# A change to a kernel

A Trainium2 kernel in raw Bass. Each change is traced through the code before it is run; then its result is given, and at the end why.

## The inputs

The reference program's inputs, by name, type and shape:

~~~text
x: float32 [16, 256, 256]
ctx_1024: float32 [16, 256, 256]
g_xattn: float32 [1]
g_ffn: float32 [1]
L0_xattn_Wq: float32 [256, 256]
L0_xattn_bq: float32 [256]
L0_xattn_Wk: float32 [256, 256]
L0_xattn_bk: float32 [256]
L0_xattn_Wv: float32 [256, 256]
L0_xattn_bv: float32 [256]
L0_xattn_Wo: float32 [256, 256]
L0_xattn_bo: float32 [256]
L0_ffn_W_r: float32 [256, 256]
L0_ffn_W_k: float32 [256, 256]
L0_ffn_W_v: float32 [256, 256]
L0_ffn_mu_r: float32 [256]
L0_ffn_mu_k: float32 [256]
~~~

## The kernel

This version passes the check below. Parts that the changes do not touch are left out, as marked.

~~~python
import concourse.bass as bass
from concourse import mybir
from contextlib import ExitStack
def flamingo_block(nc, x, ctx_t, g_xattn, g_ffn, w_q, b_q, w_k, b_k, w_v, b_v, w_o, b_o,
                   w_r, w_kf, w_vf, mu_r, mu_k, out):
    F32, F32R, BF16 = mybir.dt.float32, mybir.dt.float32r, mybir.dt.bfloat16
    ALU, ACT, AX = mybir.AluOpType, mybir.ActivationFunctionType, mybir.AxisListType
    SP, PE = mybir.EngineType.SP, mybir.EngineType.PE
    DVE, ACTE, POOL = mybir.EngineType.DVE, mybir.EngineType.Activation, mybir.EngineType.Pool
    B, T, D = x.shape
    H = 16
    DH = D // H
    HALF = 64
    P = 128
    C = T // P
    FC = D // P
    GH = 4
    G = H // GH
    BAND = P + HALF
    UNITS = G * C
    PAD = P // GH
    SHIFT = 4 * DH
    MASKED = -3.0e38
    EPS = 1e-5
    LOOP_FROM, LOOP_TO = 5, B - 1
    LAST = B + 3
    x_v = x.rearrange("b (c p) d -> b p c d", p=P)
    ctx_v = ctx_t.rearrange("b (f p) t -> b p f t", p=P)
    out_v = out.rearrange("b (c p) d -> b p c d", p=P)
    q_scratch = nc.dram_tensor("q_scratch", [2, 2, D, T], F32, kind="Internal").ap()
    k_scratch = nc.dram_tensor("k_scratch", [2, 2, D, T], F32, kind="Internal").ap()
    es = ExitStack()
    with es:
        def sb(name, shape, dt=F32):
            return es.enter_context(nc.sbuf_tensor(name, shape, dt))
        def pairs(name, shape, dt=F32):
            return [sb(f"{name}{i}", shape, dt) for i in range(2)]
        def sem(name):
            return es.enter_context(nc.semaphore(name))
        W = {"k": w_k, "v": w_v, "q": w_q, "o": w_o, "r": w_r, "kf": w_kf, "vf": w_vf}
        NAMES = list(W)
        w_hi = {n: sb(f"w_hi_{n}", [P, FC, D], F32R) for n in NAMES}
        w_lo = {n: sb(f"w_lo_{n}", [P, FC, D], F32R) for n in NAMES}
        cols = sb("cols", [P, 5, FC])
        bq_scaled = sb("bq_scaled", [P, FC])
        bo_row = sb("bo_row", [P, D])
        bo_gated = sb("bo_gated", [P, D])
        gates = sb("gates", [P, 2])
        gate = sb("gate", [P, 2])
        half_gate = sb("half_gate", [P, 1])
        ident = sb("ident", [P, P])
        ident_b = sb("ident_b", [P, P], BF16)
        mask_f = sb("mask_f", [P, C, 2, BAND])
        mask_b = sb("mask_b", [P, C, 2 * BAND], BF16)
        neg_half = sb("neg_half", [P, C])
        q_tail = sb("q_tail", [P - SHIFT, 1, T])
        k_tail = sb("k_tail", [P - SHIFT, 1, T])
        x_in = pairs("x_in", [P, C, D])
        ctx_in = pairs("ctx_in", [P, FC, T])
        stats1, mv1, rstd1 = sb("stats1", [P, C, 6]), sb("mv1", [P, C, 2]), sb("rstd1", [P, C])
        var1 = sb("var1", [P, C])
        xn = sb("xn", [P, C, D])
        xnt_hi, xnt_lo = sb("xnt_hi", [P, FC, T], F32R), sb("xnt_lo", [P, FC, T], F32R)
        ctx_hi, ctx_lo = sb("ctx_hi", [P, FC, T], F32R), sb("ctx_lo", [P, FC, T], F32R)
        q_parts = sb("q_parts", [P, 2, FC, T], F32R)
# ... lines 66 to 81 left out
        x2n = sb("x2n", [P, C, D])
        x2t = sb("x2t", [P, FC, T + 1])
        step = sb("step", [P, FC, T])
        mr, mk = sb("mr", [P, FC, T]), sb("mk", [P, FC, T])
        mr_hi, mr_lo = sb("mr_hi", [P, FC, T], F32R), sb("mr_lo", [P, FC, T], F32R)
        mk_hi, mk_lo = sb("mk_hi", [P, FC, T], F32R), sb("mk_lo", [P, FC, T], F32R)
        gate_r = sb("gate_r", [P, C, D])
        k_relu, k_sq = sb("k_relu", [P, FC, T]), sb("k_sq", [P, FC, T])
        ka_hi, ka_lo = sb("ka_hi", [P, FC, T], F32R), sb("ka_lo", [P, FC, T], F32R)
        y = sb("y", [P, C, D])
        result = sb("result", [P, C, D])
        w_raw = dict(zip(NAMES, (x_res, x_bias, x2[0], x2[1], mr, mk, k_sq)))
        ps_scores = es.enter_context(nc.psum_tensor("ps_scores", [P, 2, 512], F32))
        ps_probs = es.enter_context(nc.psum_tensor("ps_probs", [P, 2, 512], F32))
        ps_pv = es.enter_context(nc.psum_tensor("ps_pv", [P, 512], F32))
        bank_x = es.enter_context(nc.psum_tensor("bank_x", [P, 512], F32))
        bank_y = es.enter_context(nc.psum_tensor("bank_y", [P, 512], F32))
        bank_z = es.enter_context(nc.psum_tensor("bank_z", [P, 512], F32))
        weights_in, small_in = sem("weights_in"), sem("small_in")
        gates_done, ident_done, const_done = sem("gates_done"), sem("ident_done"), sem("const_done")
        w_scaled, w_hi_done, w_lo_done = sem("w_scaled"), sem("w_hi_done"), sem("w_lo_done")
        mask_done, bias_done, tails_set = sem("mask_done"), sem("bias_done"), sem("tails_set")
        dve_settled, pool_settled = sem("dve_settled"), sem("pool_settled")
        x_loaded, ctx_loaded, res_loaded = sem("x_loaded"), sem("ctx_loaded"), sem("res_loaded")
        q_spilled, k_spilled = sem("q_spilled"), sem("k_spilled")
        q_stacked, k_stacked, stored = sem("q_stacked"), sem("k_stacked"), sem("stored")
        max_placed = [sem(f"max_placed{g}") for g in range(G)]
        (stats1_done, mv1_done, var1_done, rstd1_done, xn_done, xnt_ready, xnt_hi_done,
         xnt_lo_done) = (sem(n) for n in ("stats1_done", "mv1_done", "var1_done", "rstd1_done",
                                          "xn_done", "xnt_ready", "xnt_hi_done", "xnt_lo_done"))
        ctx_hi_done, ctx_lo_done = sem("ctx_hi_done"), sem("ctx_lo_done")
        q_ready, q_hi_done, q_lo_done = sem("q_ready"), sem("q_hi_done"), sem("q_lo_done")
        k_ready, k_hi_done, k_lo_done = sem("k_ready"), sem("k_hi_done"), sem("k_lo_done")
        v_ready, v_done = sem("v_ready"), sem("v_done")
        scores_ready = [sem(f"scores_ready{u}") for u in range(UNITS)]
        max_done = [sem(f"max_done{u}") for u in range(UNITS)]
        maxt_ready = [sem(f"maxt_ready{g}") for g in range(G)]
# ... lines 119 to 140 left out
        def wait(eng, s, b, per_batch=1):
            if not isinstance(b, int):
                eng.wait_ge(s, b * per_batch + per_batch)
            elif b >= 0:
                eng.wait_ge(s, (min(b, B - 1) + 1) * per_batch)
        def settle(eng, s):
            eng.sem_inc(s, 1)
        def at(a, b):
            return a[b] if isinstance(b, int) else a[bass.ds(b, 1)].rearrange("o p c d -> (o p) c d")
        def run(eng, iteration):
            for i in range(LOOP_FROM):
                iteration(i, i % 2)
            with eng.Fori(LOOP_FROM, LOOP_TO - 1, 2) as i:
                iteration(i, LOOP_FROM % 2)
                iteration(i + 1, (LOOP_FROM + 1) % 2)
            for i in range(LOOP_TO, LAST):
                iteration(i, i % 2)
        def has(b):
            return not isinstance(b, int) or 0 <= b < B
        def probs_unit(i, slot):
            return (slot + UNITS // 2) % UNITS, (i - 1 if slot >= UNITS // 2 else i - 2)
        def pv_unit(i, slot):
            return probs_unit(i, slot - 1) if slot else probs_unit(i - 1, UNITS - 1)
        block = es.enter_context(nc.Block())
        @block.sync
        def _(sp):
            for n, col in enumerate((b_q, b_k, b_v, mu_r, mu_k)):
                sp.dma_start(cols[:, n, :], col).then_inc(small_in, 16)
            sp.dma_start(gates[:, 0:1], g_xattn.to_broadcast([P, 1])).then_inc(small_in, 16)
            sp.dma_start(gates[:, 1:2], g_ffn.to_broadcast([P, 1])).then_inc(small_in, 16)
            sp.dma_start(bo_row[:], b_o.to_broadcast([P, D])).then_inc(small_in, 16)
            def load_x(b, p):
                wait(sp, xn_done, b - 2)
                sp.dma_start(x_in[p][:], at(x_v, b)).then_inc(x_loaded, 16)
            def load_ctx(b, p):
                wait(sp, ctx_lo_done, b - 2)
                sp.dma_start(ctx_in[p][:], at(ctx_v, b)).then_inc(ctx_loaded, 16)
            load_x(0, 0)
            load_ctx(0, 0)
            for n in NAMES:
                sp.dma_start(w_raw[n][:], W[n].rearrange("(f p) d -> p f d", p=P)).then_inc(weights_in, 16)
            sp.wait_ge(const_done, 2)
            for stack, tail in ((q_stack, q_tail), (k_stack, k_tail)):
                for p in range(2):
                    sp.dma_start(stack[p][SHIFT:P, :, :].bitcast(F32),
                                 tail[:].to_broadcast([P - SHIFT, H, T])).then_inc(tails_set, 16)
            sp.wait_ge(tails_set, 64)
            def spill_k(b, p):
                wait(sp, k_lo_done, b)
                wait(sp, k_stacked, b - 2, 64)
                sp.dma_start(k_scratch[p].rearrange("s (f r) t -> r s f t", f=FC),
                             k_parts[:].bitcast(F32)).then_inc(k_spilled, 16)
            def stack_k(b, p):
                wait(sp, k_spilled, b, 16)
                wait(sp, shifted_ready[UNITS - 1], b - 2)
                for n, part in enumerate((0, 0, 1, 1)):
                    sp.dma_start(k_stack[p][DH * n:DH * n + DH, :, :].bitcast(F32),
                                 k_scratch[p, part].rearrange("(h d) t -> d h t", d=DH)
                                 ).then_inc(k_stacked, 16)
            def spill_q(b, p):
                wait(sp, q_lo_done, b)
                wait(sp, q_stacked, b - 2, 80)
                sp.dma_start(q_scratch[p].rearrange("s (f r) t -> r s f t", f=FC),
                             q_parts[:].bitcast(F32)).then_inc(q_spilled, 16)
            def stack_q(b, p):
                wait(sp, q_spilled, b, 16)
                wait(sp, shifted_ready[UNITS - 1], b - 2)
                for n, part in enumerate((0, 1, 0, 1)):
                    sp.dma_start(q_stack[p][DH * n:DH * n + DH, :, :].bitcast(F32),
                                 q_scratch[p, part].rearrange("(h d) t -> d h t", d=DH)
                                 ).then_inc(q_stacked, 16)
                sp.dma_start(q_stack[p][SHIFT:SHIFT + 2, :, :].bitcast(F32),
                             q_tail[0:2, :, :].to_broadcast([2, H, T])).then_inc(q_stacked, 16)
            def place_max(b, p, g):
                wait(sp, maxt_lo_done[g], b)
                for part in range(2):
                    sp.dma_start(q_stack[p][SHIFT + part:SHIFT + part + 1, GH * g:GH * g + GH, :]
                                 .rearrange("o h (c t) -> o (h c) t", c=C).bitcast(F32),
                                 neg_max[:, g, part, :].bitcast(F32)).then_inc(max_placed[g], 16)
            def load_res(b):
                wait(sp, bias_added, b - 1)
                sp.dma_start(x_res[:], at(x_v, b)).then_inc(res_loaded, 16)
            def store(b):
                wait(sp, result_done, b)
                sp.dma_start(at(out_v, b), result[:]).then_inc(stored, 16)
            def iteration(i, p):
                if isinstance(i, int) and i == 2:
                    sp.wait_ge(w_lo_done, len(NAMES))
                if has(i - 2):
                    place_max(i - 2, p, 3)
                if has(i + 1):
                    load_x(i + 1, 1 - p)
                if has(i - 2):
                    load_res(i - 2)
                if has(i - 1):
                    place_max(i - 1, 1 - p, 0)
                if has(i):
                    spill_k(i, p)
                if has(i - 1):
                    place_max(i - 1, 1 - p, 1)
                if has(i):
                    stack_k(i, p)
                    spill_q(i, p)
                    stack_q(i, p)
                if has(i + 1):
                    load_ctx(i + 1, 1 - p)
                if has(i - 1):
                    place_max(i - 1, 1 - p, 2)
                if has(i - 3):
                    store(i - 3)
            run(sp, iteration)
            sp.wait_ge(stored, 16 * B)
        @block.tensor
        def _(pe):
            def product(dst, lhs, rhs, n):
                terms = [(l, r, f) for l, r in ((0, 0), (1, 0), (0, 1)) for f in range(n)]
                for k, (l, r, f) in enumerate(terms):
                    last = nc.tensor.matmul(dst, lhs(l, f), rhs(r, f), start=(k == 0),
                                            stop=(k == len(terms) - 1))
                return last
            def natural(bank, acts, w):
                for c in range(C):
                    last = product(bank[:, c * D:(c + 1) * D],
                                   lambda l, f: acts[l][:, f, c * P:(c + 1) * P],
                                   lambda r, f: (w_hi, w_lo)[r][w][:, f, :], FC)
                return last
            def transposed(bank, acts, w):
                for o in range(FC):
                    last = product(bank[:, o * T:(o + 1) * T],
                                   lambda l, f: (w_hi, w_lo)[l][w][:, f, o * P:(o + 1) * P],
                                   lambda r, f: acts[r][:, f, :], FC)
                return last
            def transpose_tokens(bank, src):
                for f in range(FC):
                    for c in range(C):
                        last = nc.tensor.transpose(bank[:, f * T + c * P:f * T + (c + 1) * P],
                                                   src[:, c, f * P:(f + 1) * P], ident[:])
                return last
            def scores(b, p, u):
                g, c = divmod(u, C)
                if u == 0:
                    wait(pe, k_stacked, b, 64)
                    wait(pe, q_stacked, b, 80)
                    wait(pe, max_done[UNITS - 1], b - 1)
                else:
                    wait(pe, max_done[u - 1], b)
                for j in range(GH):
# ... lines 288 to 297 left out
            def shifted(b, p, u):
                g, c = divmod(u, C)
                wait(pe, max_placed[g], b, 32)
                if u == 0:
                    wait(pe, exp_done[UNITS - 1], b - 1)
                else:
                    wait(pe, exp_done[u - 1], b)
                for j in range(GH):
# ... lines 306 to 312 left out
            def max_transpose(b, p, g, bank):
                wait(pe, max_done[C * g + C - 1], b)
                nc.tensor.transpose(bank[0:GH * C, 0:P],
                                    row_max[p][:, g, :, :].rearrange("q h c -> q (h c)"),
                                    ident[:]).then_inc(maxt_ready[g], 1)
            def pv(b, p, u):
                g, c = divmod(u, C)
                wait(pe, band_done[u], b)
                if u == 0:
                    wait(pe, v_done, b)
                if c == 0:
                    if g:
                        wait(pe, pv_out[g - 1], b)
                    else:
                        wait(pe, pv_out[G - 1], b - 1)
                for j in range(GH):
                    last = nc.tensor.matmul(ps_pv[PAD * j:PAD * (j + 1), c * HALF:c * HALF + BAND],
                                            v_aug[p][:, c, GH * g + j, :], probs[u % 4][:, j, :],
                                            start=(c == 0), stop=(c == C - 1), skip_group_check=True,
                                            tile_position=(0, PAD * j))
                last.then_inc(pv_done[u], 1)
            def iteration(i, p):
                a, b1, b2, b3 = i, i - 1, i - 2, i - 3
                if isinstance(i, int) and i == 2:
                    pe.wait_ge(w_lo_done, len(NAMES))
                for slot in range(UNITS):
                    if has(b1):
                        scores(b1, 1 - p, slot)
                    u, bu = probs_unit(i, slot)
                    if has(bu):
                        shifted(bu, p if slot < UNITS // 2 else 1 - p, u)
                    if slot == 0 and has(b2):
                        wait(pe, att_lo_done, b2 - 1)
                        max_transpose(b2, p, 3, bank_y)
                    if slot == 0 and has(b1):
                        wait(pe, y_done, b3 - 1)
                        natural(bank_x, (ctx_hi, ctx_lo), "v").then_inc(v_ready, 1)
                    if slot == 1 and has(b3):
                        wait(pe, x2n_done, b3)
                        wait(pe, maxt_lo_done[3], b2)
                        transpose_tokens(bank_y, x2n).then_inc(x2t_ready, 1)
                    if slot == 2 and has(b1):
                        wait(pe, x2_done, b3)
                        max_transpose(b1, 1 - p, 0, bank_z)
                    if slot == 2 and has(a):
                        wait(pe, xn_done, a)
                        wait(pe, v_done, b1)
                        transpose_tokens(bank_x, xn).then_inc(xnt_ready, 1)
                    if slot == 3 and has(a):
                        wait(pe, ctx_lo_done, a)
                        wait(pe, xnt_lo_done, a)
                        transposed(bank_x, (ctx_hi, ctx_lo), "k").then_inc(k_ready, 1)
                    if slot == 4 and has(b1):
                        wait(pe, maxt_lo_done[0], b1)
                        max_transpose(b1, 1 - p, 1, bank_z)
                    if slot == 4 and has(b3):
                        wait(pe, mr_lo_done, b3)
                        wait(pe, x2t_done, b3)
                        natural(bank_y, (mr_hi, mr_lo), "r").then_inc(r_ready, 1)
                    if slot == 4 and has(a):
                        wait(pe, k_lo_done, a)
                        transposed(bank_x, (xnt_hi, xnt_lo), "q").then_inc(q_ready, 1)
                    if slot == 5 and has(b3):
                        wait(pe, mk_lo_done, b3)
                        wait(pe, q_lo_done, a)
                        transposed(bank_x, (mk_hi, mk_lo), "kf").then_inc(kf_ready, 1)
                    if slot == 5 and has(b2):
                        wait(pe, pv_out[G - 1], b2)
                        wait(pe, r_done, b3)
                        wait(pe, maxt_lo_done[1], b1)
                        for c, bank in enumerate((bank_y, bank_z)):
                            for g in range(G):
                                last = nc.tensor.transpose(bank[:, g * P:(g + 1) * P],
                                                           heads_t[:, g, c * P:(c + 1) * P], ident[:])
                            last.then_inc(heads_ready[c], 1)
                    if slot == 6 and has(b1):
                        wait(pe, k_relu_done, b3)
                        max_transpose(b1, 1 - p, 2, bank_x)
                    if slot == 6 and has(b2):
                        wait(pe, heads_done[1], b2)
                        transpose_tokens(bank_y, heads).then_inc(att_ready, 1)
                    if slot == 7 and has(b2):
                        wait(pe, att_lo_done, b2)
                        natural(bank_z, (att_hi, att_lo), "o").then_inc(o_ready, 1)
                    if slot == 7 and has(b3):
                        wait(pe, ka_lo_done, b3)
                        wait(pe, maxt_lo_done[2], b1)
                        natural(bank_x, (ka_hi, ka_lo), "vf").then_inc(vf_ready, 1)
                    u, bu = pv_unit(i, slot)
                    if has(bu):
                        pv(bu, p if slot <= UNITS // 2 else 1 - p, u)
            pe.wait_ge(ident_done, 3)
            pe.wait_ge(mask_done, 3)
            pe.wait_ge(tails_set, 64)
            pe.wait_ge(w_lo_done, 3)
            run(pe, iteration)
        @block.scalar
        def _(act):
            act.wait_ge(small_in, 16 * 8)
            nc.scalar.activation(gate[:], gates[:], ACT.Tanh).then_inc(gates_done, 1)
            def split_ctx(b, p):
                wait(act, ctx_loaded, b, 16)
                wait(act, v_ready, b - 1)
                nc.scalar.activation(ctx_hi[:], ctx_in[p][:], ACT.Copy).then_inc(ctx_hi_done, 1)
            def hi(src, dst, bias, ready, used, done, b):
                wait(act, ready, b)
                wait(act, used[0], b - 1, used[1])
                for f in range(FC):
                    last = nc.scalar.activation(dst[:, f, :], src[:, f * T:(f + 1) * T],
                                                ACT.Identity, bias=bias[:, f:f + 1])
                last.then_inc(done, 1)
            def exponent(b, u):
                wait(act, shifted_ready[u], b)
                if u >= 4:
                    wait(act, pv_done[u - 4], b)
                else:
                    wait(act, pv_done[u + 4], b - 1)
                nc.scalar.activation(probs[u % 4][:].rearrange("p (a e) q -> p a (e q)", a=2),
                                     ps_probs[:, :, 0:2 * BAND], ACT.Exp).then_inc(exp_done[u], 1)
            def max_hi(b, g, bank):
                wait(act, maxt_ready[g], b)
                wait(act, max_placed[g], b - 1, 32)
                nc.scalar.activation(neg_max[:, g, 0, :], bank[0:GH * C, 0:P], ACT.Copy,
                                     scale=-1.0).then_inc(maxt_hi_done[g], 1)
            def iteration(i, p):
                a, b1, b2, b3 = i, i - 1, i - 2, i - 3
                if isinstance(i, int) and i == 2:
                    act.wait_ge(w_lo_done, len(NAMES))
                for slot in range(UNITS):
                    u, bu = probs_unit(i, slot)
# ... lines 443 to 446 left out
                    if slot == 0 and has(b1):
                        wait(act, v_ready, b1)
                        wait(act, pv_done[UNITS - 1], b1 - 2)
                        nc.scalar.activation(v_aug[1 - p][:, :, :, 0:DH],
                                             bank_x[:].rearrange("p (c h d) -> p c h d", c=C, h=H),
                                             ACT.Copy).then_inc(v_done, 1)
                    if slot == 1 and has(a):
                        split_ctx(a, p)
                    if slot == 1 and has(b3):
                        wait(act, x2t_ready, b3)
                        wait(act, mk_done, b3 - 1)
                        nc.scalar.activation(x2t[:, :, 1:T + 1],
                                             bank_y[:].rearrange("p (f t) -> p f t", f=FC),
                                             ACT.Copy).then_inc(x2t_done, 1)
                    if slot == 2 and has(b1):
                        max_hi(b1, 0, bank_z)
                    if slot == 2 and has(a):
                        wait(act, xnt_ready, a)
                        wait(act, q_ready, a - 1)
                        nc.scalar.activation(xnt_hi[:].rearrange("p f t -> p (f t)"), bank_x[:],
                                             ACT.Copy).then_inc(xnt_hi_done, 1)
                    if slot == 3 and has(a):
                        hi(bank_x, k_parts[:, 0], cols[:, 1, :], k_ready, (k_spilled, 16),
                           k_hi_done, a)
                    if slot == 4 and has(b1):
                        max_hi(b1, 1, bank_z)
                    if slot == 4 and has(b3):
                        wait(act, r_ready, b3)
                        wait(act, y_done, b3 - 1)
                        nc.scalar.activation(gate_r[:].rearrange("p c d -> p (c d)"), bank_y[:],
                                             ACT.Tanh, scale=0.5).then_inc(r_done, 1)
                    if slot == 4 and has(a):
                        hi(bank_x, q_parts[:, 0], bq_scaled, q_ready, (q_spilled, 16), q_hi_done, a)
                    if slot == 5 and has(b3):
                        wait(act, kf_ready, b3)
                        wait(act, k_sq_done, b3 - 1)
                        nc.scalar.activation(k_relu[:].rearrange("p f t -> p (f t)"), bank_x[:],
                                             ACT.Relu).then_inc(k_relu_done, 1)
                    if slot == 6 and has(b1):
                        max_hi(b1, 2, bank_x)
                    if slot == 6 and has(b2):
                        hi(bank_y, att_hi, cols[:, 2, :], att_ready, (o_ready, 1), att_hi_done, b2)
                    u, bu = pv_unit(i, slot)
                    if has(bu) and u % C == C - 1:
                        g = u // C
                        wait(act, pv_done[u], bu)
                        if g == 0:
                            wait(act, heads_ready[1], bu - 1)
                        nc.scalar.activation(heads_t[:, g, :], ps_pv[:, 0:T],
                                             ACT.Copy).then_inc(pv_out[g], 1)
            act.wait_ge(const_done, 2)
            act.wait_ge(bias_done, 2)
            run(act, iteration)
        @block.vector
        def _(dve):
            dve.wait_ge(small_in, 16 * 8)
            nc.vector.tensor_scalar(bq_scaled[:], cols[:, 0, :], DH ** -0.5, None,
                                    ALU.mult).then_inc(bias_done, 1)
            dve.wait_ge(gates_done, 1)
            nc.vector.tensor_scalar(bo_gated[:], bo_row[:], gate[:, 0:1], None,
                                    ALU.mult).then_inc(bias_done, 1)
            nc.vector.tensor_scalar(half_gate[:], gate[:, 1:2], 0.5, None,
                                    ALU.mult).then_inc(bias_done, 1)
            dve.wait_ge(weights_in, 16 * len(NAMES))
            dve.wait_ge(bias_done, 3)
            nc.vector.tensor_scalar(w_raw["q"][:], w_raw["q"][:], DH ** -0.5, None, ALU.mult)
            nc.vector.tensor_scalar(w_raw["o"][:], w_raw["o"][:], gate[:, 0:1], None, ALU.mult)
            nc.vector.tensor_scalar(w_raw["vf"][:], w_raw["vf"][:], half_gate[:], None,
                                    ALU.mult).then_inc(w_scaled, 1)
            dve.wait_ge(w_scaled, 1)
            for n in NAMES:
                nc.vector.tensor_copy(w_hi[n][:], w_raw[n][:]).then_inc(w_hi_done, 1)
            for n, name in enumerate(NAMES):
                dve.wait_ge(w_hi_done, n + 1)
                nc.vector.tensor_tensor(w_lo[name][:], w_raw[name][:], w_hi[name][:],
                                        ALU.subtract).then_inc(w_lo_done, 1)
            def statistics(src, stats, mv, stats_sem, mv_sem, b):
                for c in range(C):
                    last = nc.vector.bn_stats(stats[:, c, :], src[:, c, :])
                last.then_inc(stats_sem, 1)
                wait(dve, stats_sem, b)
                settle(dve, dve_settled)
                for c in range(C):
                    last = nc.vector.bn_aggr(mv[:, c, :], stats[:, c:c + 1, :])
                last.then_inc(mv_sem, 1)
            def normalise(dst, src, mv, rstd):
                for c in range(C):
                    last = nc.vector.tensor_scalar(dst[:, c, :], src[:, c, :], mv[:, c, 0:1],
                                                   rstd[:, c:c + 1], ALU.subtract, ALU.mult)
                return last
            def lo(src, hi_part, dst, bias, done, b):
                for f in range(FC):
                    last = nc.vector.scalar_tensor_tensor(
                        out=dst[:, f, :], in0=src[:, f * T:(f + 1) * T], scalar=bias[:, f:f + 1],
                        in1=hi_part[:, f, :], op0=ALU.add, op1=ALU.subtract)
                last.then_inc(done, 1)
            def maxima(b, p, u):
                g, c = divmod(u, C)
                wait(dve, scores_ready[u], b)
                if u % C == 0:
                    wait(dve, maxt_ready[g], b - 2)
                nc.vector.tensor_reduce(
                    row_max[p][:, g, :, c].rearrange("q (a e) -> q a e", a=2),
                    ps_scores[:, :, 0:2 * BAND].rearrange("q a (e k) -> q a e k", e=2),
                    AX.X, ALU.max).then_inc(max_done[u], 1)
            def max_lo(b, g, bank):
                wait(dve, maxt_hi_done[g], b)
                nc.vector.scalar_tensor_tensor(
                    out=neg_max[:, g, 1, :], in0=bank[0:GH * C, 0:P], scalar=-1.0,
                    in1=neg_max[:, g, 0, :], op0=ALU.mult, op1=ALU.subtract
                ).then_inc(maxt_lo_done[g], 1)
            def iteration(i, p):
                a, b1, b2, b3 = i, i - 1, i - 2, i - 3
                if isinstance(i, int) and i == 2:
                    dve.wait_ge(w_lo_done, len(NAMES))
                for slot in range(UNITS):
                    if has(b1):
                        maxima(b1, 1 - p, slot)
                    if slot == 0 and has(b3):
                        wait(dve, rstd2_done, b3)
                        wait(dve, x2t_ready, b3 - 1)
                        normalise(x2n, x2[1 - p], mv2, rstd2).then_inc(x2n_done, 1)
                    if slot == 0 and has(b2):
                        max_lo(b2, 3, bank_y)
                    if slot == 0 and has(a):
                        wait(dve, x_loaded, a, 16)
                        wait(dve, xn_done, a - 1)
                        wait(dve, var1_done, a - 1)
                        statistics(x_in[p], stats1, mv1, stats1_done, mv1_done, a)
                    if slot == 1 and has(a):
                        wait(dve, rstd1_done, a)
                        wait(dve, xnt_ready, a - 1)
                        normalise(xn, x_in[p], mv1, rstd1).then_inc(xn_done, 1)
                    if slot == 2 and has(b3):
                        wait(dve, step_done, b3)
                        for dst, m, done, lo_done in ((mr, 3, mr_done, mr_lo_done),
                                                      (mk, 4, mk_done, mk_lo_done)):
                            wait(dve, lo_done, b3 - 1)
                            for f in range(FC):
                                last = nc.vector.scalar_tensor_tensor(
                                    out=dst[:, f, :], in0=step[:, f, :], scalar=cols[:, m, f:f + 1],
                                    in1=x2t[:, f, 0:T], op0=ALU.mult, op1=ALU.add)
                            last.then_inc(done, 1)
                        wait(dve, mr_done, b3)
                        wait(dve, r_ready, b3 - 1)
                        nc.vector.tensor_copy(mr_hi[:], mr[:]).then_inc(mr_hi_done, 1)
                    if slot == 2 and has(b1):
                        max_lo(b1, 0, bank_z)
                    if slot == 2 and has(a):
                        wait(dve, xnt_hi_done, a)
                        nc.vector.tensor_tensor(xnt_lo[:].rearrange("p f t -> p (f t)"), bank_x[:],
                                                xnt_hi[:].rearrange("p f t -> p (f t)"),
                                                ALU.subtract).then_inc(xnt_lo_done, 1)
                    if slot == 3 and has(b3):
                        wait(dve, mk_done, b3)
                        wait(dve, kf_ready, b3 - 1)
                        nc.vector.tensor_copy(mk_hi[:], mk[:]).then_inc(mk_hi_done, 1)
                        wait(dve, mr_hi_done, b3)
                        nc.vector.tensor_tensor(mr_lo[:], mr[:], mr_hi[:],
                                                ALU.subtract).then_inc(mr_lo_done, 1)
                    if slot == 3 and has(a):
                        wait(dve, k_hi_done, a)
                        lo(bank_x, k_parts[:, 0], k_parts[:, 1], cols[:, 1, :], k_lo_done, a)
                    if slot == 4 and has(b1):
                        max_lo(b1, 1, bank_z)
                    if slot == 4 and has(a):
                        wait(dve, q_hi_done, a)
                        lo(bank_x, q_parts[:, 0], q_parts[:, 1], bq_scaled, q_lo_done, a)
                    if slot == 5 and has(b2):
                        for c, bank in enumerate((bank_y, bank_z)):
                            v = bank[:].rearrange("q (h r) -> q h r", h=H)
                            wait(dve, heads_ready[c], b2)
                            wait(dve, heads_done[c], b2 - 1)
                            wait(dve, att_ready, b2 - 1)
                            nc.vector.reciprocal(inv_sum[:, c, :], v[:, :, DH]).then_inc(inv_done[c], 1)
                            wait(dve, inv_done[c], b2)
                            nc.vector.tensor_tensor(
                                heads[:, c, :].rearrange("q (h d) -> q h d", h=H), v[:, :, 0:DH],
                                inv_sum[:, c, :].unsqueeze(2).to_broadcast([P, H, DH]),
                                ALU.mult).then_inc(heads_done[c], 1)
                    if slot == 6 and has(b1):
                        max_lo(b1, 2, bank_x)
                    if slot == 6 and has(b2):
                        wait(dve, att_hi_done, b2)
                        lo(bank_y, att_hi, att_lo, cols[:, 2, :], att_lo_done, b2)
                    if slot == 6 and has(b3):
                        wait(dve, k_sq_done, b3)
                        wait(dve, vf_ready, b3 - 1)
                        nc.vector.tensor_copy(ka_hi[:], k_sq[:]).then_inc(ka_hi_done, 1)
                        wait(dve, ka_hi_done, b3)
                        nc.vector.tensor_tensor(ka_lo[:], k_sq[:], ka_hi[:],
                                                ALU.subtract).then_inc(ka_lo_done, 1)
                    if slot == 7 and has(b2):
                        wait(dve, o_ready, b2)
                        wait(dve, bias_added, b2)
                        wait(dve, result_done, b2 - 2)
                        nc.vector.tensor_tensor(x2[p][:].rearrange("p c d -> p (c d)"), bank_z[:],
                                                x_bias[:].rearrange("p c d -> p (c d)"),
                                                ALU.add).then_inc(x2_done, 1)
# ... lines 646 to 649 left out
                    if slot == 7 and has(b3):
                        wait(dve, vf_ready, b3)
                        wait(dve, r_done, b3)
                        wait(dve, result_done, b3 - 1)
                        nc.vector.scalar_tensor_tensor(
                            out=y[:].rearrange("p c d -> p (c d)"),
                            in0=gate_r[:].rearrange("p c d -> p (c d)"), scalar=1.0, in1=bank_x[:],
                            op0=ALU.add, op1=ALU.mult).then_inc(y_done, 1)
            run(dve, iteration)
        @block.gpsimd
        def _(pool):
# ... lines 661 to 666 left out
            def band(t, c, heads_, fill):
                first = HALF if c == 0 else P
                nc.gpsimd.affine_select(out=t[:, :, 0:first], in_=t[:, :, 0:first],
                                        compare_op=ALU.is_ge, fill=fill,
                                        base=HALF if c == 0 else 0, pattern=[[0, heads_], [1, first]],
                                        channel_multiplier=-1)
                return nc.gpsimd.affine_select(out=t[:, :, first:BAND], in_=t[:, :, first:BAND],
                                               compare_op=ALU.is_ge, fill=fill, base=0,
                                               pattern=[[0, heads_], [-1, BAND - first]],
                                               channel_multiplier=1)
# ... lines 677 to 692 left out
            def rstd(var, mv, dst, mv_sem, var_sem, rstd_sem, used, b):
                wait(pool, mv_sem, b)
                wait(pool, used, b - 1)
                settle(pool, pool_settled)
                nc.gpsimd.tensor_scalar(var[:], mv[:, :, 1], EPS, None, ALU.add).then_inc(var_sem, 1)
                wait(pool, var_sem, b)
                nc.gpsimd.tensor_tensor(dst[:], var[:], neg_half[:], ALU.pow).then_inc(rstd_sem, 1)
            def iteration(i, p):
                a, b1, b2, b3 = i, i - 1, i - 2, i - 3
                if isinstance(i, int) and i == 2:
                    pool.wait_ge(w_lo_done, len(NAMES))
                for slot in range(UNITS):
                    if slot == 6 and has(b3):
                        wait(pool, k_relu_done, b3)
                        wait(pool, ka_lo_done, b3 - 1)
                        nc.gpsimd.tensor_tensor(k_sq[:], k_relu[:], k_relu[:],
                                                ALU.mult).then_inc(k_sq_done, 1)
                    u, bu = probs_unit(i, slot)
                    if has(bu):
# ... lines 712 to 716 left out
                    if slot == 1 and has(b3):
                        wait(pool, x2t_done, b3)
                        wait(pool, mk_done, b3 - 1)
                        nc.gpsimd.tensor_tensor(step[:], x2t[:, :, 1:T + 1], x2t[:, :, 0:T],
                                                ALU.subtract).then_inc(step_done, 1)
                    if slot == 1 and has(a):
                        wait(pool, ctx_hi_done, a)
                        wait(pool, v_ready, a - 1)
                        nc.gpsimd.tensor_tensor(ctx_lo[:], ctx_in[p][:], ctx_hi[:],
                                                ALU.subtract).then_inc(ctx_lo_done, 1)
                    if slot == 3 and has(b2):
                        wait(pool, res_loaded, b2, 16)
# ... lines 729 to 732 left out
                    if slot == 4 and has(b3):
                        wait(pool, mk_hi_done, b3)
                        wait(pool, kf_ready, b3 - 1)
                        nc.gpsimd.tensor_tensor(mk_lo[:], mk[:], mk_hi[:],
                                                ALU.subtract).then_inc(mk_lo_done, 1)
                    if slot == 7 and has(b2):
                        rstd(var2, mv2, rstd2, mv2_done, var2_done, rstd2_done, x2n_done, b2)
# ... lines 740 to 745 left out
_INS = ['x', 'ctx_t', 'g_xattn', 'g_ffn', 'w_q', 'b_q', 'w_k', 'b_k', 'w_v', 'b_v', 'w_o', 'b_o',
        'w_r', 'w_kf', 'w_vf', 'mu_r', 'mu_k']
def kernel(x, ctx_1024, g_xattn, g_ffn, L0_xattn_Wq, L0_xattn_bq, L0_xattn_Wk, L0_xattn_bk,
# ... lines 749 to 754 left out
    def columns(v):
        return np.asarray(v).reshape(2, 128).T
    def transposed(w):
        return np.swapaxes(np.asarray(w), -1, -2)
# ... lines 759 to 770 left out
    for name in _INS:
        a = np.ascontiguousarray(laid_out[name])
        arrays[f"in_{name}"] = a
        args.append(nc.dram_tensor(f"in_{name}", a.shape, mybir.dt.from_np(a.dtype),
                                   kind="ExternalInput").ap())
    args.append(nc.dram_tensor("out_x", (16, 256, 256), mybir.dt.float32, kind="ExternalOutput").ap())
# ... lines 777 to 780 left out
~~~

## The check

Each version is built for the chip and then run in the instruction-level simulator with its race detector on. The run must end, and the outputs must be finite and agree with the reference within bounds. A version can fail by a data race, a semaphore race, a deadlock, NaN or inf, wrong values, a read of memory that it has not written, or a refusal by the build. The simulator fills memory that was never written with NaN and refuses most reads of bytes that still belong to an earlier tile. The race detector takes semaphore waits and drains, with what follows from them, as order. Queue order serves between TensorE's matmuls and transposes, except in the row-tile case below; on another engine it does not order a compute instruction's write after an earlier compute instruction's read, whatever the distance. It also counts as data races, when nothing orders them, two engines on one PSUM bank and 32-partition quadrant, reads included; two matmuls from different row tiles of one tiling mode into one bank and quadrant; and two Pool instructions in which different Q7 cores both read or both write the same 16 partitions, the cores being counted from each operand's start partition. A wait on an engine's compute instruction covers its earlier compute instructions. Most reads of SBUF or PSUM bytes last written under another tensor's name are refused, padding included.

## Change 1, to the kernel above

~~~diff
--- before.py
+++ after.py
@@ -39,6 +39,7 @@
             return es.enter_context(nc.semaphore(name))
         W = {"k": w_k, "v": w_v, "q": w_q, "o": w_o, "r": w_r, "kf": w_kf, "vf": w_vf}
         NAMES = list(W)
+        FIRST = NAMES[:3]
         w_hi = {n: sb(f"w_hi_{n}", [P, FC, D], F32R) for n in NAMES}
         w_lo = {n: sb(f"w_lo_{n}", [P, FC, D], F32R) for n in NAMES}
         cols = sb("cols", [P, 5, FC])
@@ -97,7 +98,7 @@
         bank_x = es.enter_context(nc.psum_tensor("bank_x", [P, 512], F32))
         bank_y = es.enter_context(nc.psum_tensor("bank_y", [P, 512], F32))
         bank_z = es.enter_context(nc.psum_tensor("bank_z", [P, 512], F32))
-        weights_in, small_in = sem("weights_in"), sem("small_in")
+        first_in, weights_in, small_in = sem("first_in"), sem("weights_in"), sem("small_in")
         gates_done, ident_done, const_done = sem("gates_done"), sem("ident_done"), sem("const_done")
         w_scaled, w_hi_done, w_lo_done = sem("w_scaled"), sem("w_hi_done"), sem("w_lo_done")
         mask_done, bias_done, tails_set = sem("mask_done"), sem("bias_done"), sem("tails_set")
@@ -178,13 +179,13 @@
             load_x(0, 0)
             load_ctx(0, 0)
             for n in NAMES:
-                sp.dma_start(w_raw[n][:], W[n].rearrange("(f p) d -> p f d", p=P)).then_inc(weights_in, 16)
+                sp.dma_start(w_raw[n][:], W[n].rearrange("(f p) d -> p f d", p=P)
+                             ).then_inc(first_in if n in FIRST else weights_in, 16)
             sp.wait_ge(const_done, 2)
             for stack, tail in ((q_stack, q_tail), (k_stack, k_tail)):
                 for p in range(2):
                     sp.dma_start(stack[p][SHIFT:P, :, :].bitcast(F32),
                                  tail[:].to_broadcast([P - SHIFT, H, T])).then_inc(tails_set, 16)
-            sp.wait_ge(tails_set, 64)
             def spill_k(b, p):
                 wait(sp, k_lo_done, b)
                 wait(sp, k_stacked, b - 2, 64)
@@ -238,6 +239,8 @@
                     spill_k(i, p)
                 if has(i - 1):
                     place_max(i - 1, 1 - p, 1)
+                if isinstance(i, int) and i == 0:
+                    sp.wait_ge(tails_set, 64)
                 if has(i):
                     stack_k(i, p)
                     spill_q(i, p)
@@ -403,7 +406,6 @@
                         pv(bu, p if slot <= UNITS // 2 else 1 - p, u)
             pe.wait_ge(ident_done, 3)
             pe.wait_ge(mask_done, 3)
-            pe.wait_ge(tails_set, 64)
             pe.wait_ge(w_lo_done, 3)
             run(pe, iteration)
         @block.scalar
@@ -495,31 +497,39 @@
                         nc.scalar.activation(heads_t[:, g, :], ps_pv[:, 0:T],
                                              ACT.Copy).then_inc(pv_out[g], 1)
             act.wait_ge(const_done, 2)
-            act.wait_ge(bias_done, 2)
+            act.wait_ge(bias_done, 1)
             run(act, iteration)
         @block.vector
         def _(dve):
             dve.wait_ge(small_in, 16 * 8)
             nc.vector.tensor_scalar(bq_scaled[:], cols[:, 0, :], DH ** -0.5, None,
                                     ALU.mult).then_inc(bias_done, 1)
-            dve.wait_ge(gates_done, 1)
-            nc.vector.tensor_scalar(bo_gated[:], bo_row[:], gate[:, 0:1], None,
-                                    ALU.mult).then_inc(bias_done, 1)
-            nc.vector.tensor_scalar(half_gate[:], gate[:, 1:2], 0.5, None,
-                                    ALU.mult).then_inc(bias_done, 1)
-            dve.wait_ge(weights_in, 16 * len(NAMES))
-            dve.wait_ge(bias_done, 3)
-            nc.vector.tensor_scalar(w_raw["q"][:], w_raw["q"][:], DH ** -0.5, None, ALU.mult)
-            nc.vector.tensor_scalar(w_raw["o"][:], w_raw["o"][:], gate[:, 0:1], None, ALU.mult)
-            nc.vector.tensor_scalar(w_raw["vf"][:], w_raw["vf"][:], half_gate[:], None,
-                                    ALU.mult).then_inc(w_scaled, 1)
-            dve.wait_ge(w_scaled, 1)
-            for n in NAMES:
-                nc.vector.tensor_copy(w_hi[n][:], w_raw[n][:]).then_inc(w_hi_done, 1)
-            for n, name in enumerate(NAMES):
-                dve.wait_ge(w_hi_done, n + 1)
-                nc.vector.tensor_tensor(w_lo[name][:], w_raw[name][:], w_hi[name][:],
-                                        ALU.subtract).then_inc(w_lo_done, 1)
+            def split_weights(names, first):
+                for n, name in enumerate(names):
+                    nc.vector.tensor_copy(w_hi[name][:], w_raw[name][:]).then_inc(w_hi_done, 1)
+                for n, name in enumerate(names):
+                    dve.wait_ge(w_hi_done, first + n + 1)
+                    nc.vector.tensor_tensor(w_lo[name][:], w_raw[name][:], w_hi[name][:],
+                                            ALU.subtract).then_inc(w_lo_done, 1)
+            def first_weights():
+                dve.wait_ge(first_in, 16 * len(FIRST))
+                nc.vector.tensor_scalar(w_raw["q"][:], w_raw["q"][:], DH ** -0.5, None,
+                                        ALU.mult).then_inc(w_scaled, 1)
+                dve.wait_ge(w_scaled, 1)
+                split_weights(FIRST, 0)
+            def other_weights():
+                dve.wait_ge(gates_done, 1)
+                nc.vector.tensor_scalar(bo_gated[:], bo_row[:], gate[:, 0:1], None,
+                                        ALU.mult).then_inc(bias_done, 1)
+                nc.vector.tensor_scalar(half_gate[:], gate[:, 1:2], 0.5, None,
+                                        ALU.mult).then_inc(bias_done, 1)
+                dve.wait_ge(weights_in, 16 * (len(NAMES) - len(FIRST)))
+                dve.wait_ge(bias_done, 3)
+                nc.vector.tensor_scalar(w_raw["o"][:], w_raw["o"][:], gate[:, 0:1], None, ALU.mult)
+                nc.vector.tensor_scalar(w_raw["vf"][:], w_raw["vf"][:], half_gate[:], None,
+                                        ALU.mult).then_inc(w_scaled, 1)
+                dve.wait_ge(w_scaled, 2)
+                split_weights(NAMES[len(FIRST):], len(FIRST))
             def statistics(src, stats, mv, stats_sem, mv_sem, b):
                 for c in range(C):
                     last = nc.vector.bn_stats(stats[:, c, :], src[:, c, :])
@@ -577,6 +587,17 @@
                         wait(dve, rstd1_done, a)
                         wait(dve, xnt_ready, a - 1)
                         normalise(xn, x_in[p], mv1, rstd1).then_inc(xn_done, 1)
+                    if isinstance(i, int) and (i, slot) == (0, 1):
+                        first_weights()
+                    if isinstance(i, int) and (i, slot) == (0, 7):
+                        other_weights()
+                    if slot == 2 and has(b1):
+                        max_lo(b1, 0, bank_z)
+                    if slot == 2 and has(a):
+                        wait(dve, xnt_hi_done, a)
+                        nc.vector.tensor_tensor(xnt_lo[:].rearrange("p f t -> p (f t)"), bank_x[:],
+                                                xnt_hi[:].rearrange("p f t -> p (f t)"),
+                                                ALU.subtract).then_inc(xnt_lo_done, 1)
                     if slot == 2 and has(b3):
                         wait(dve, step_done, b3)
                         for dst, m, done, lo_done in ((mr, 3, mr_done, mr_lo_done),
@@ -590,13 +611,6 @@
                         wait(dve, mr_done, b3)
                         wait(dve, r_ready, b3 - 1)
                         nc.vector.tensor_copy(mr_hi[:], mr[:]).then_inc(mr_hi_done, 1)
-                    if slot == 2 and has(b1):
-                        max_lo(b1, 0, bank_z)
-                    if slot == 2 and has(a):
-                        wait(dve, xnt_hi_done, a)
-                        nc.vector.tensor_tensor(xnt_lo[:].rearrange("p f t -> p (f t)"), bank_x[:],
-                                                xnt_hi[:].rearrange("p f t -> p (f t)"),
-                                                ALU.subtract).then_inc(xnt_lo_done, 1)
                     if slot == 3 and has(b3):
                         wait(dve, mk_done, b3)
                         wait(dve, kf_ready, b3 - 1)
~~~

### Trace

1. The hunks in order.
- `FIRST = NAMES[:3]`, that is k, v, q. New semaphore `first_in`.
- SP: the DMAs for k, v, q increment `first_in`, the other four `weights_in`. `sp.wait_ge(tails_set, 64)` moves into iteration 0, before `stack_k`.
- PE: `pe.wait_ge(tails_set, 64)` is removed.
- ACT: the `bias_done` wait drops from 2 to 1.
- DVE: the weight preparation splits into `first_weights` at (0, 1) and `other_weights` at (0, 7). It touches `w_raw`, `w_hi`, `w_lo`, `bo_gated`, `half_gate`, `w_scaled`, `w_hi_done`, `w_lo_done`, `bias_done`.
- DVE slot 2: `max_lo(b1, 0, bank_z)` and the `xnt_lo` subtraction move ahead of the b3 block.

2. Counts on the DMA semaphores. Three DMAs give `first_in` 48, and DVE waits for `16 * len(FIRST)` = 48. Four give `weights_in` 64, and DVE waits for 16 * (7 − 3) = 64. The Trainium skill, "DMA: Bandwidth & Descriptors", warns that a partial count on a shared semaphore does not say which bytes landed. Both waits take the full total, so no mix of increments meets them early.

3. Counts on the DVE semaphores. `w_scaled` reaches 1 after the q scaling and 2 after the vf scaling, with waits for 1 and 2 directly after. The wait for 2 is on the vf instruction and covers the earlier o scaling. `split_weights(FIRST, 0)` waits `w_hi_done` 1, 2, 3. The second call has first = 3 and waits 4, 5, 6, 7. `w_lo_done` is 3 after k, v, q and 7 at the end. The second `w_scaled` increment comes long after the wait for 1 on the same engine.

4. Does iteration 0 deadlock now that weights are split inside it? PE waits `w_lo_done` ≥ 3 before its loop, so `first_weights` must not depend on PE.
- DVE slot 0: `x_loaded` 16; waits for batch −1 are skipped by `elif b >= 0`; then statistics.
- DVE slot 1: `rstd1_done` from Pool, `xnt_ready` for −1 skipped, normalise, then `first_weights`, which needs only `first_in`.
- PE then runs the slot 2 transpose (`xn_done` 1), ACT makes `xnt_hi`, DVE makes `xnt_lo`, and k and q follow in slots 3 and 4.
- Pool's prologue and its `rstd1` call are in left-out lines.
- `other_weights` needs `gates_done` (ACT's first instruction), `weights_in` and its own `bias_done` increments.
- Iteration 2 waits for `w_lo_done` 7, which DVE delivers at the end of iteration 0.
The printed waits form no cycle.

5. Are aliased `w_raw` buffers overwritten before they are read? `w_raw` maps k→`x_res`, v→`x_bias`, q→`x2[0]`, o→`x2[1]`, r→`mr`, kf→`mk`, vf→`k_sq`.
- `x_res`: `load_res(i - 2)` first runs at i = 2, after `sp.wait_ge(w_lo_done, len(NAMES))`.
- `x_bias`: written for b2 on Pool, from i = 2, behind Pool's equal wait.
- `x2[p]`: DVE slot 7 for b2, from i = 2, behind `dve.wait_ge(w_lo_done, len(NAMES))`.
- `mr`, `mk`, `k_sq`: b3 work, from i = 3.
The wait for 7 is on DVE's last subtraction and covers every earlier read of `w_raw`. The tensors keep their names, so the name rule is met.

6. Do PE reads of weights come after their writers? In iterations 0 and 1, b2 and b3 are negative, so PE uses "k" (slot 3), "q" (slot 4) and "v" (slot 0, i = 1). All lie under `w_lo_done` 3, whose third increment is `w_lo["q"]`, after the three copies. "o" is first used at i = 2 and "r", "kf", "vf" at i = 3, behind `pe.wait_ge(w_lo_done, len(NAMES))`. These reads are ordered.

7. Is `bias_done` ≥ 1 on ACT a wait that different increments can meet? All three increments are DVE instructions, and the first is `bq_scaled`, which ACT reads in `hi(bank_x, q_parts[:, 0], bq_scaled, ...)`. The second increment is issued in slot 7 of iteration 0, after DVE waited `q_hi_done` 1 in slot 4. ACT raises that only after passing its `bias_done` wait. So the value 1 can only come from `bq_scaled`. DVE's own read of `bq_scaled` in `lo` follows the same `q_hi_done` wait. ACT's printed code reads neither `bo_gated` nor `half_gate`.

8. The moved `bo_gated` write. Its reader is not printed; Pool's slot 3 block for b2 is partly left out. That block starts at i = 2, behind `pool.wait_ge(w_lo_done, len(NAMES))`, which covers the earlier `bo_gated` instruction on DVE. `half_gate` is read as a pointer scalar after `dve.wait_ge(bias_done, 3)`. `gate` is read after `gates_done`. Pool's prologue is unprinted and unchanged by the diff.

9. The tail DMAs. They write `stack[p][SHIFT:P]` with DH = 16, so partitions 64 to 127, for both stacks and both parities, 4 × 16 = 64. Overlapping writes are the last DMA of `stack_q` (rows 64 and 65) and `place_max`.
- Iteration 0 on SP: `load_x(1, 1)`, `spill_k(0, 0)`, then the wait for 64, then `stack_k`, `spill_q`, `stack_q`. The two earlier DMAs touch `x_in[1]`, `k_parts` and `k_scratch`, not the stacks.
- `place_max` first runs at i = 1.
The Trainium skill's DMA page says one queue does not order two DMAs; the explicit wait before issue supplies the order.

10. Does PE still see the tails? `scores` at u = 0 waits `k_stacked` 64 and `q_stacked` 80 for batch 0. Those DMAs are issued after SP's `tails_set` wait, so the tails precede them, for parity 1 as well, since 64 counts all four. The matmul bodies of `scores` and `shifted` are left out; `shifted` first runs at i = 1, slot 4, after `scores`. The chain replaces the removed wait.

11. The slot 2 reorder on DVE, for a middle trip i = 6 (a = 6, b1 = 5, b3 = 3).
- `max_lo(5, 0, bank_z)` waits `maxt_hi_done[0]`. ACT's slot 2 needs PE's slot 2 transpose, which waits `max_done[1]` (DVE slot 1) and `x2_done` for 3 (DVE iteration 5).
- `xnt_lo` waits `xnt_hi_done`. That needs `xn_done` 7 (DVE slot 1), `v_done` and `q_ready` for 5.
Neither needs `mr_done` or `mk_done` of this trip; ACT and Pool wait `mk_done` for b3 − 1 only. `bank_z` and `bank_x` are read after ACT's read completes, and PE rewrites them behind `maxt_lo_done[0]` and `xnt_lo_done`. The b3 block shares no buffer with the moved instructions and keeps all its waits. At i = 16 only b1 and b3 blocks run, at i = 17 and 18 only b3; the same waits hold.

12. The loop. `isinstance(i, int)` is tested first, so `(i, slot) == (0, 1)` is never evaluated on a register value. Iteration 0 is below `LOOP_FROM` = 5 and is unrolled. The operands and engines of the moved instructions are unchanged, and one semaphore is added.

13. Weighing. No fault is found in the printed lines. The values are computed by the same instructions with the same scalings. The riskiest access is PE's read of stack rows 64 to 127 without its own `tails_set` wait. It is closed by `sp.wait_ge(tails_set, 64)` ahead of `stack_k`, joined to PE's `k_stacked` and `q_stacked` waits. The remaining risk lies in Pool's unprinted prologue. The forecast is a pass.

Verdict before the run: it passes the check (chance of passing: 88 in 100).

### Result

The version failed with a semaphore race.

~~~text
SemaphoreRace: SP (I-74) increments semaphore 114:x_loaded from 16 to 32 and is not ordered after DVE (I-3395)'s wait for it >= 16, which can be met by SP (I-60) (incremented it to 16) and also by this update: on hardware the wait may pass after either.
~~~

## Trying a fix

I-60 is the DMA of `load_x(0, 0)`; I-74 is that of `load_x(1, 1)` in SP's iteration 0; I-3395 is DVE's wait for 16 in slot 0. `load_x(1, 1)` skips its `xn_done` wait, since b - 2 is -1, so early engine completions of I-74 may fill the 16 while part of batch 0 is still missing. Before the change, `sp.wait_ge(tails_set, 64)` stood ahead of it. The tail DMAs follow I-60 on the queue, so their full count likely covered I-60's increments. Moving that wait behind `load_x(1, 1)` helped set the fault off. The new increment must come after I-60's or after DVE's wait. A wait in `load_x` on the previous batch's count supplies this directly and leaves the tail wait late. `load_ctx(1, 1)` already follows `k_lo_done`.

~~~diff
--- before.py
+++ after.py
@@ -173,4 +173,5 @@
             def load_x(b, p):
                 wait(sp, xn_done, b - 2)
+                wait(sp, x_loaded, b - 1, 16)
                 sp.dma_start(x_in[p][:], at(x_v, b)).then_inc(x_loaded, 16)
             def load_ctx(b, p):
~~~

`load_x(1, 1)` now issues only after `x_loaded` has reached 16, which only I-60 can supply, so I-74 comes after the counted increments. Later batches wait for 16 * b, which the preceding loads deliver without help from another engine, so no cycle arises. Batch 0 skips the wait. The tail wait still precedes every write to the stacks. The remaining risk is a second race that this message hid, likely around left-out Pool lines; a pass is expected. Chance of passing: 88 in 100.

The patched version passed the check.

The run confirms that SP's wait on `x_loaded` closes the reported race; which earlier wait had done so was not tested alone, and the patched version was not run on a chip. The patch cures the fault and gives up the overlap of the first two loads. For b ≥ 2 the added wait looks redundant after `k_spilled`. "every write to the stacks" is too wide: the tail DMAs themselves write them before that wait.

## Why change 1 failed

A competing increment must follow the wait or the increments that the wait counted. The old `tails_set` wait gave the second order: the Trainium skill, "DMA: Bandwidth & Descriptors", says an engine's increment lands after its earlier writes. DVE's earlier `weights_in` wait also held back its read. The page reports stale partitions on trn2 from a shared semaphore: on a chip `bn_stats` could read `x_in[0]` too early.

The trace in hindsight. Step 9 listed `load_x(1, 1)` as now running before the `tails_set` wait and dismissed it: "The two earlier DMAs touch `x_in[1]`, `k_parts` and `k_scratch`, not the stacks." It tested buffers only and assumed that the moved wait guarded nothing but the tail rows. It never asked which semaphore that DMA increments.

Step 2 cited the shared-semaphore warning but applied it to `first_in` and `weights_in` alone. Step 4 wrote "DVE slot 0: `x_loaded` 16" as a liveness fact, without asking which increments could supply that 16.

Step 13's "No fault is found in the printed lines" falls with step 9.

To carry over. When a wait on an engine that issues DMAs moves later, list each DMA that is now issued before it and check the semaphore it increments as well as the buffer it writes. If an earlier DMA on that semaphore can still be in flight, its consumer's wait can be met by a mix of the two DMAs' increments, above all on the first trip, where the `b - 2` guards are skipped.
